# A change to a kernel

A Trainium2 kernel in Tile for eight cores. Each change is traced through the code before it is run; then its result is given, and at the end why.

## The inputs

From the reference program:

~~~python
kernel_name = 'mk_macaron_d1_jaxref_r8_aa2826'
_drawn_inputs = setup_float32
def setup_float32(seed: int=0):
    np.random.seed(seed)
    _w = jnp.asarray
    def _L0_attn_setup():
        import jax, jax.numpy as jnp
        import numpy as np
        from math import sqrt
        ROPE_BASE = 6000.0
        def _rope_tables(seq_len, rope_dim, dtype):
            inv_freq = 1.0 / ROPE_BASE ** (jnp.arange(0, rope_dim, 2, dtype=jnp.float32) / rope_dim)
            t = jnp.arange(seq_len, dtype=jnp.float32)
            freqs = jnp.outer(t, inv_freq)
            emb = jnp.concatenate([freqs, freqs], axis=-1)
            return (jnp.cos(emb).astype(dtype), jnp.sin(emb).astype(dtype))
        def _rotate_half(x):
            x1, x2 = jnp.split(x, 2, axis=-1)
            return jnp.concatenate([-x2, x1], axis=-1)
        key = jax.random.key(0)
        k1, k2, k3 = jax.random.split(key, 3)
        B, S, D = (2, 256, 128)
        H, DK = (16, 64)
        x = jax.random.normal(k1, (B, S, D), dtype=jnp.float32)
        W_qkv = jax.random.normal(k2, (3, H, DK, D), dtype=jnp.float32) * 0.02
        W_o = jax.random.normal(k3, (D, H * DK), dtype=jnp.float32) * 0.02
        return {'x': x, 'W_qkv': W_qkv, 'W_o': W_o}
    _L0_attn_in = _L0_attn_setup()
    def _L0_ffn_setup():
        import jax, jax.numpy as jnp
        import numpy as np
        B, S, D, H, DOUT, E, K = (4, 256, 128, 128, 128, 8, 2)
        key = jax.random.key(0)
        k1, k2, k3, k4 = jax.random.split(key, 4)
        x = jax.random.normal(k1, (B, S, D), dtype=jnp.float32)
        Wr = jax.random.normal(k2, (D, E), dtype=jnp.float32) * 0.02
        Wi = jax.random.normal(k3, (E, D, H), dtype=jnp.float32) * 0.02
        Wo = jax.random.normal(k4, (E, H, DOUT), dtype=jnp.float32) * 0.02
        return {'x': x, 'Wr': Wr, 'Wi': Wi, 'Wo': Wo}
    _L0_ffn_in = _L0_ffn_setup()
    _d = {'L0_attn_x': _L0_attn_in['x'], 'L0_attn_W_qkv': _L0_attn_in['W_qkv'], 'L0_attn_W_o': _L0_attn_in['W_o'], 'L0_ffn_Wr': _L0_ffn_in['Wr'], 'L0_ffn_Wi': _L0_ffn_in['Wi'], 'L0_ffn_Wo': _L0_ffn_in['Wo']}
    _x0 = _d['L0_attn_x']
    _d['L0_attn_x'] = jax.random.normal(jax.random.fold_in(jax.random.key(0), 1), (16, 512, 128), dtype=_x0.dtype)
    del _x0
    return _d
def setup_float32(seed=0):
    import zlib
    import numpy as np
    out = dict(_drawn_inputs(seed))
    spreads = {}
    factors = {'L0_attn_W_qkv': 3.395,
     'L0_attn_W_o': 3.444,
     'L0_ffn_Wr': 5.525,
     'L0_ffn_Wi': 4.832,
     'L0_ffn_Wo': 4.82}
    for name, (base, spread) in spreads.items():
        noise = np.random.default_rng([zlib.crc32(name.encode()), seed]).standard_normal(out[name].shape)
        drawn = base * np.exp(spread * noise) if base else spread * noise
        out[name] = jnp.asarray(drawn.astype(out[name].dtype))
    for name, factor in factors.items():
        out[name] = (out[name] * factor).astype(out[name].dtype)
    return out
def setup_inputs():
    return {k: jnp.asarray(v).astype(jnp.bfloat16) for k, v in setup_float32(0).items()}
~~~

## The kernel

This version passes the check below.

~~~python
import ml_dtypes
import numpy as np
import concourse.bass as bass
import concourse.tile as tile
from concourse import mybir
BF = mybir.dt.bfloat16
F32 = mybir.dt.float32
ACTF = mybir.ActivationFunctionType
ALU = mybir.AluOpType
AX = mybir.AxisListType
S = 512
D = 128
H = 16
DK = 64
E = 8
B = 2
NU = 4
UT = 256
ROPE_BASE = 6000.0
HP = {'OMq', 'OT', 'LTx', 'OM', 'OTq', 'LTs'}
W = (9,1,1,1,1,8,2,3)
SAFE = 1.0e-25
ENG = mybir.EngineType
KEEP = (1,0,0,0)
KEEPQ = (1,0)
def input_shard_spec():
    return {"L0_attn_x": (("core_a", "core_b", "hbm"), None, None)}
def _rope_table():
    rope_dim = DK // 2
    inv_freq = 1.0 / ROPE_BASE ** (np.arange(0, rope_dim, 2, dtype=np.float32) / rope_dim)
    t = np.arange(S, dtype=np.float32)
    freqs = np.outer(t, inv_freq).astype(np.float32)
    emb = np.concatenate([freqs, freqs], axis=-1)
    cos, sin = np.cos(emb).T, np.sin(emb).T.copy()
    sin[: rope_dim // 2] *= -1.0
    cos4, sin4 = np.tile(cos, (4, 1)), np.tile(sin, (4, 1))
    tab = np.zeros((128, 2, 2, UT), ml_dtypes.bfloat16)
    for hf in range(2):
        tab[:, hf, 0] = cos4[:, hf * UT : (hf + 1) * UT]
        tab[:, hf, 1] = sin4[:, hf * UT : (hf + 1) * UT]
    return tab.reshape(128, 4 * UT)
class K:
    def __init__(self, tc, ins, outs):
        self.tc, self.nc, self.ins, self.out = tc, tc.nc, ins, outs[0]
    def run(self):
        tc, nc = self.tc, self.nc
        nc.scalar.preload_act_table_set("natural_log_exp_and_others")
        with (
            tc.sbuf_pool(name="per", bufs=1) as per,
            tc.sbuf_pool(name="wk", bufs=2) as wk,
            tc.tile_pool(name="dr", bufs=1, space=bass.MemoryType.DRAM) as dr,
            tc.psum_pool(name="ps", bufs=2) as ps,
        ):
            self.per, self.wk, self.ps, self.dr = per, wk, ps, dr
            every = per.tile([128, NU, 8, 2 * D], BF, name="every")
            self.every = every
            self.flags = per.tile([128, 8, 1], F32, name="flags")
            with tc.collective(
                replica_groups=[list(range(8))],
                shared_outs=[every[:], self.flags[:]],
                sems=NU + 2,
            ) as cc:
                self.cc = cc
                self.loads()
                self.prologue()
                sched = self.schedule()
                n = 0
                while n < 40:
                    k = 2 if n < 12 else 1
                    if k == 2:
                        self.Aquad(n // 8, n % 8)
                    elif n < 24:
                        self.Apair(n // 8, n % 8)
                    else:
                        self.Aq(n // 8 - 3, n % 8)
                    for i in range(n, n + k):
                        for f, *a in sched.get(i, []):
                            if f.__name__ in HP:
                                with tc.high_priority():
                                    f(*a)
                            else:
                                f(*a)
                    n += k
                self.flushA()
                self.guard()
                self.OTq(1, 1)
                self.OMq(1)
                self.F2h(7, 1)
                c = self.ctx["F2", 7]
                self.ffn_router(c)
                self.products(c, 0, big=False, act=4)
                self.ffn_sum(c, 0, 1)
                self.sendq(1)
                for u in range(3):
                    cc.wait_inc(cc.sems[u], 16, acquire=[every[:, u]])
                for t in range(2):
                    cc.wait_inc(cc.sems[3 + t], 16, acquire=[every[:, 3, :, t * D : (t + 1) * D]])
            self.store()
            self.fallback()
    def store(self):
        nc = self.nc
        for u in range(NU):
            b, hf = u // 2, u % 2
            for t in range(2):
                dst = self.out.rearrange("(r b) (h t p) d -> b h t p r d", b=B, h=2, t=2)[b, hf, t]
                nc.sync.dma_start(out=dst, in_=self.every[:, u, :, t * D : (t + 1) * D])
    def guard(self):
        nc, wk = self.nc, self.wk
        rcs = self.rcs[:].rearrange("p u m a b -> p (u m a b)")
        chk = wk.tile([128, 128], F32, name="chk", bufs=1)
        ok = wk.tile([128, 1], F32, name="ok", bufs=1)
        self.okc = wk.tile([128, 1], F32, name="okc", bufs=1)
        ones = self.per.tile([128, 128], F32, name="ones")
        nc.gpsimd.memset(ones[:], 1.0)
        nc.vector.tensor_scalar(chk[:], rcs, SAFE, None, ALU.is_ge)
        nc.vector.scalar_tensor_tensor(chk[:], rcs, 1.0 / SAFE, chk[:], ALU.is_le, ALU.mult)
        nc.vector.tensor_reduce(ok[:], chk[:], axis=AX.X, op=ALU.min)
        p = self.ps.tile([128, 1], F32, name="ok_p", tag="o", bufs=2)
        nc.tensor.matmul(p[:], ones[:], ok[:], start=True, stop=True)
        nc.vector.tensor_copy(self.okc[:], p[:])
        self.cc.remote_dma_broadcast_einops(
            self.flags[:], self.okc[:], remote_sem=self.cc.sems[NU + 1], repeat="R p f -> S p R f"
        )
        self.cc.wait_inc(self.cc.sems[NU + 1], 16, acquire=[self.flags[:]])
        tot = wk.tile([128, 1], F32, name="tot", bufs=1)
        nc.vector.reduce_sum(tot[:], self.flags[:].rearrange("p r o -> p (r o)"), axis=AX.X)
        self.toti = wk.tile([128, 1], mybir.dt.int32, name="toti", bufs=1)
        nc.vector.tensor_copy(self.toti[:], tot[:])
    def fallback(self):
        nc, tc = self.nc, self.tc
        n_ok = nc.values_load(self.toti[0:1, 0:1], min_val=0, max_val=1024)
        with tc.If(n_ok < 1024):
            for u in range(NU):
                self.LTs(u)
                self.LTx(u)
                for g in range(4):
                    self.QKa(u, g)
                    self.QKn(u, g)
                if u % 2 == 1:
                    for v in (u - 1, u):
                        self.ats[v] = self.wk.tile([128, 2, H, DK], BF, name="at", bufs=3)
                        for h in range(H):
                            for qt in range(2):
                                self.attend(v, h, qt)
                        for k in range(4):
                            self.OT(v, k)
                        self.OM(v)
            with tc.collective(
                replica_groups=[list(range(8))], shared_outs=[self.every[:]], sems=NU
            ) as cc:
                self.cc = cc
                for u in range(NU):
                    self.F2h(2 * u, 2)
                    c = self.ctx["F2", 2 * u]
                    self.ffn_router(c)
                    for t in range(2):
                        self.products(c, t, big=False)
                    self.ffn_sum(c, 0, 2)
                    self.send(u)
                for u in range(NU):
                    cc.wait_inc(cc.sems[u], 16, acquire=[self.every[:, u]])
            self.store()
    def attend(self, u, h, qt):
        nc, wk = self.nc, self.wk
        b, nk = u // 2, 2 * (u % 2) + qt + 1
        i, j = h // 4, (h % 4) * 32
        s = self.s_ps([128, 4, 128], name="f_p")
        for kt in range(nk):
            for src in (self.rot, self.nop):
                nc.tensor.matmul(
                    s[:, kt],
                    src[u][j : j + 32, i, 0, qt * 128 : qt * 128 + 128],
                    src[2 * b + kt // 2][j : j + 32, i, 1, (kt % 2) * 128 : (kt % 2) * 128 + 128],
                    start=src is self.rot,
                    stop=src is self.nop,
                    tile_position=(j, 0),
                )
        sf = wk.tile([128, 4, 128], F32, name="sf", tag="yprod1", bufs=2)
        nc.scalar.activation(sf[:, 0:nk], s[:, 0:nk], ACTF.Copy, scale=0.125)
        nc.gpsimd.affine_select(
            sf[:, nk - 1], sf[:, nk - 1], [[-1, 128]], ALU.is_ge, -3.0e38, base=0, channel_multiplier=1
        )
        mx = wk.tile([128, 1], F32, name="fmx", bufs=2)
        nc.vector.tensor_reduce(
            mx[:], sf[:, 0:nk].rearrange("p a b -> p (a b)"), axis=AX.X, op=ALU.max
        )
        nc.vector.tensor_scalar(mx[:], mx[:], -1.0, None, ALU.mult)
        pe = wk.tile([128, 4, 128], BF, name="pe", tag="yprod2", bufs=8)
        nc.scalar.activation(pe[:, 0:nk], sf[:, 0:nk], ACTF.Exp, bias=mx[:])
        tp = self.w_ps([128, 4, 128], BF, name="ft_p")
        for kt in range(nk):
            nc.tensor.transpose(tp[:, kt], pe[:, kt], self.ident[:])
        pT = wk.tile([128, 4, 128], BF, name="pT", tag="yprod2", bufs=8)
        nc.vector.tensor_copy(pT[:, 0:nk], tp[:, 0:nk])
        o = self.ps.tile([128, DK + 1], F32, name="fo_p", tag="o", bufs=2)
        for kt in range(nk):
            nc.tensor.matmul(
                o[:], pT[:, kt], self.V[2 * b + kt // 2][:, kt % 2, h], start=kt == 0, stop=kt == nk - 1
            )
        rc = wk.tile([128, 1], F32, name="frc", bufs=2)
        nc.vector.reciprocal(rc[:], o[:, DK : DK + 1])
        nc.vector.tensor_scalar(self.ats[u][:, qt, h], o[:, 0:DK], rc[:], None, ALU.mult)
    def prologue(self):
        self.ctx = {}
        with self.tc.manual_schedule(engines={ENG.PE, ENG.Activation, ENG.DVE}):
            self.head()
    def head(self):
        nc, wk = self.nc, self.wk
        self.warm(W[0])
        xin = self.x[:].rearrange("p b t d -> p (b t) d")
        xTb = self.per.tile([128, 8, D], BF, name="xTb1")
        g = self.per.tile([128, 8, E], F32, name="g8")
        st = wk.tile([128, 8, 6], F32, name="bnst")
        mv = wk.tile([128, 8, 2], F32, name="bnmv")
        rs = self.per.tile([128, 8], F32, name="rs8")
        c = dict(nt=8, xin=xin, xTb=xTb, g=g, prods={}, xo=[x[:] for x in self.x1])
        self.ctx["F1"] = c
        cb = [None, None]
        def xt(b):
            p = self.w_ps([128, 4, D], BF, name="xT_p")
            for t in range(4 * b, 4 * b + 4):
                nc.tensor.transpose(p[:, t - 4 * b], xin[:, t], self.ident[:])
                nc.vector.bn_stats(st[:, t], xin[:, t])
            nc.scalar.copy(xTb[:, 4 * b : 4 * b + 4], p[:])
            for t in range(4 * b, 4 * b + 4):
                nc.vector.bn_aggr(mv[:, t], st[:, t])
        def logits(b):
            lp = self.ps.tile([128, 4, E], F32, name="lg_p", tag="o", bufs=2)
            for t in range(4 * b, 4 * b + 4):
                nc.tensor.matmul(lp[:, t - 4 * b], xTb[:, t], self.wrh[:], start=True, stop=False)
                nc.tensor.matmul(lp[:, t - 4 * b], xTb[:, t], self.wrl[:], start=False, stop=True)
            r = rs[:, 4 * b : 4 * b + 4]
            nc.scalar.activation(r, mv[:, 4 * b : 4 * b + 4, 1], ACTF.Ln, bias=self.eps[:])
            nc.scalar.activation(r, r, ACTF.Exp, scale=-0.5)
            lg = wk.tile([128, 4, E], F32, name="lg4")
            nc.vector.tensor_copy(lg[:], lp[:])
            cb[b] = dict(nt=4, lg=lg, rs=r, gout=g[:, 4 * b : 4 * b + 4])
        xt(0)
        self.weights_router()
        self.warm(W[1])
        logits(0)
        p = self.s_ps([128, E, D], name="wiT_p")
        wiT = self.per.tile([128, E, D], BF, name="wiT")
        for e in range(E):
            nc.tensor.matmul(p[:, e], self.wi[:, e], self.cent[:], start=True, stop=True)
        nc.scalar.copy(wiT[:, 0:4], p[:, 0:4])
        nc.scalar.copy(wiT[:, 4:8], p[:, 4:8])
        self.ffn_router(cb[0])
        xt(1)
        self.warm(W[2])
        self.wall = self.per.tile([128, E, D], BF, name="wall")
        q = self.s_ps([128, E, D], name="wall_p")
        for e in range(E):
            nc.tensor.matmul(q[:, e], wiT[:, e], self.wo[:, e], start=True, stop=True)
        nc.scalar.copy(self.wall[:, 0:4], q[:, 0:4])
        nc.scalar.copy(self.wall[:, 4:8], q[:, 4:8])
        self.warm(W[3])
        wq0 = self.transpose8(self.wq_raw[0], "wq_p")
        self.products(c, 0, big=True)
        self.products(c, 1, big=True, act=4)
        self.weights_qk(0, wq0)
        self.weights_qk(1)
        logits(1)
        self.warm(W[4])
        self.ffn_sum(c, 0, 2)
        self.warm(W[5])
        self.LTs(0)
        self.LTx(0)
        self.warm(W[6])
        self.QKa(0, 0, big=True)
        self.QKn(0, 0)
        self.weights_v()
        self.warm(W[7])
        self.ffn_router(cb[1])
        self.VV(0, 0)
        self.VV(0, 1)
    def schedule(self):
        QKa, QKn, V, relay = self.QKa, self.QKn, self.VV, self.relayout
        OT, OM, LTs, LTx = self.OT, self.OM, self.LTs, self.LTx
        c1 = self.ctx["F1"]
        d = {}
        def at(n, *steps):
            d.setdefault(n, []).extend(steps)
        def qk(u, g):
            QKa(u, g)
            QKn(u, g)
        def f1g(t):
            self.gated(c1, t)
            self.gated(c1, t + 1)
        def f1s1(t):
            self.ffn_sum(c1, t, 2)
        def f1s(t):
            self.ffn_sum2(c1, t, 2)
        def f2r(t0):
            self.ffn_router(self.ctx["F2", t0])
        def f2p(t0, t, act=0):
            self.products(self.ctx["F2", t0], t, big=False, act=act)
        def f2s(t0, t, n=2):
            self.ffn_sum(self.ctx["F2", t0], t, n)
        send, sendq = self.send, self.sendq
        F2h = self.F2h
        def f1p():
            self.products(c1, 2, big=False)
            self.products(c1, 3, big=False, act=4)
        at(0, (qk, 0, 1), (f1p,), (self.bcast_gates, c1, 4))
        at(1, (qk, 0, 2), (f1s1, 2), (LTs, 1))
        at(2, (LTx, 1), (qk, 0, 3), (relay, 0, 1), (f1g, 4))
        at(3, (qk, 1, 0), (f1s, 4))
        at(4, (V, 1, 0), (qk, 1, 1), (V, 1, 1), (LTs, 2))
        at(5, (qk, 1, 2), (f1g, 6))
        at(6, (qk, 1, 3), (relay, 1, 1), (f1s, 6))
        at(7, (LTx, 2), (LTs, 3), (self.weights_o,))
        at(8, (qk, 2, 0), (LTx, 3))
        at(9, (qk, 2, 1), (relay, 2, 0))
        at(9, (V, 2, 0), (V, 2, 1))
        at(10, (qk, 2, 2))
        at(11, (qk, 2, 3), (relay, 2, 1))
        at(12, (qk, 3, 0), (OT, 0, 0), (OT, 0, 1))
        at(13, (qk, 3, 1), (relay, 3, 0), (V, 3, 0))
        at(14, (qk, 3, 2), (V, 3, 1), (OT, 0, 2), (OT, 0, 3))
        at(15, (qk, 3, 3), (relay, 3, 1), (OM, 0))
        at(17, (OT, 1, 0), (OT, 1, 1))
        at(18, (OT, 1, 2), (OT, 1, 3), (OM, 1))
        at(19, (F2h, 0, 4))
        at(20, (f2r, 0))
        at(21, (f2p, 0, 0, 4))
        at(22, (f2p, 0, 1, 4))
        at(23, (f2s, 0, 0), (f2p, 0, 2, 4))
        at(24, (send, 0), (OT, 2, 0), (OT, 2, 1))
        at(25, (OT, 2, 2), (OT, 2, 3), (f2p, 0, 3, 4))
        at(26, (OM, 2))
        at(27, (f2s, 0, 2), (send, 1))
        at(32, (self.OTq, 0, 0))
        at(33, (self.OTq, 0, 1), (self.OMq, 0))
        at(33, (F2h, 4, 3))
        at(34, (f2r, 4))
        at(35, (f2p, 4, 0))
        at(36, (f2p, 4, 1), (f2p, 4, 2))
        at(37, (f2s, 4, 0), (send, 2))
        at(38, (f2s, 4, 2, 1), (sendq, 0), (self.OTq, 1, 0))
        return d
    def F2h(self, t0, nt):
        nc, wk = self.nc, self.wk
        xin = self.x2a[:, t0 : t0 + nt]
        p = self.w_ps([128, nt, D], name="xTf_p")
        for t in range(nt):
            nc.tensor.transpose(p[:, t], xin[:, t], self.identf[:])
        xTb = wk.tile([128, 4, D], BF, name="xTb")
        xTf = wk.tile([128, 4, D], F32, name="xTf")
        nc.scalar.copy(xTf[:, 0:nt], p[:])
        if nt == 1:
            nc.vector.tensor_copy(xTb[:, 0:nt], p[:])
        else:
            nc.gpsimd.tensor_copy(xTb[:, 0:nt], xTf[:, 0:nt])
        lp = self.w_ps([128, nt, E], name="lg_p")
        for t in range(nt):
            nc.tensor.matmul(lp[:, t], xTf[:, t], self.wrf[:], start=True, stop=True)
        mv, rs = self.stats([xin[:, t] for t in range(nt)], nt)
        lg = wk.tile([128, nt, E], F32, name=f"lg{nt}")
        nc.vector.tensor_copy(lg[:], lp[:])
        self.ctx["F2", t0] = dict(nt=nt, xin=xin, xTb=xTb, lg=lg, prods={}, rs=rs, t0=t0)
    def w_ps(self, shape, dt=F32, name="w"):
        return self.ps.tile(shape, dt, name=name, tag="w", bufs=2)
    def s_ps(self, shape, dt=F32, name="sb"):
        return self.ps.tile(shape, dt, name=name, tag="s", bufs=2)
    def loads(self):
        nc, per, ins = self.nc, self.per, self.ins
        self.x = per.tile([128, B, 4, D], BF, name="x")
        xin = ins["L0_attn_x"].rearrange("b (t p) d -> p b t d", p=128)
        nc.sync.dma_start(out=self.x[:, 0], in_=xin[:, 0])
        self.wr = per.tile([128, E], BF, name="wr")
        nc.sync.dma_start(out=self.wr[:], in_=ins["L0_ffn_Wr"][:, :])
        nc.sync.dma_start(out=self.x[:, 1], in_=xin[:, 1])
        self.wi = per.tile([128, E, D], BF, name="wi")
        nc.scalar.dma_start(out=self.wi[:], in_=ins["L0_ffn_Wi"].rearrange("e d h -> d e h"))
        self.wo = per.tile([128, E, D], BF, name="wo")
        nc.scalar.dma_start(out=self.wo[:], in_=ins["L0_ffn_Wo"].rearrange("e h d -> h e d"))
        self.wq_raw = [self.wk.tile([128, 8, D], BF, name="wq_raw", tag="xg", bufs=4) for _ in range(3)]
        wq = ins["L0_attn_W_qkv"].rearrange("q h (pl j) d -> (h pl) q j d", j=8)
        for q in range(2):
            nc.sync.dma_start(out=self.wq_raw[q][:], in_=wq[:, q])
        tab = nc.inline_tensor(_rope_table(), "rope_c")
        self.tab = per.tile([128, 2, 2, UT], BF, name="tab")
        nc.sync.dma_start(out=self.tab[:].rearrange("p a b c -> p (a b c)"), in_=tab[:, :])
        nc.sync.dma_start(out=self.wq_raw[2][:], in_=wq[:, 2])
        self.wout_raw = per.tile([128, 8, D], BF, name="wout_raw")
        nc.sync.dma_start(
            out=self.wout_raw[:], in_=ins["L0_attn_W_o"].rearrange("d (c k) -> d c k", c=8)
        )
        self.identf = per.tile([128, 128], F32, name="identf")
        nc.gpsimd.memset(self.identf[:], 1.0)
        nc.gpsimd.affine_select(
            self.identf[:], self.identf[:], [[1, 128]], ALU.is_equal, 0.0, base=0, channel_multiplier=-1
        )
        self.zero = per.tile([128, 512], BF, name="zero")
        nc.vector.memset(self.zero[:], 0.0)
        self.wm = self.ps.tile([128, 512], F32, name="warm_p", tag="o", bufs=2)
        self.ident = per.tile([128, 128], BF, name="ident")
        nc.vector.tensor_copy(self.ident[:], self.identf[:])
        self.cent = per.tile([128, 128], BF, name="cent")
        nc.vector.tensor_scalar(self.cent[:], self.identf[:], 1.0 / 128.0, None, ALU.subtract)
        self.x1 = [per.tile([128, 2, D], F32, name=f"x1_{u}") for u in range(NU)]
        self.x2a = per.tile([128, 2 * NU, D], F32, name="x2a")
        self.x2 = [self.x2a[:, 2 * u : 2 * u + 2] for u in range(NU)]
        self.resa = per.tile([128, 2 * NU, D], BF, name="resa")
        self.rcs = per.tile([128, NU, 8, 2, 2], F32, name="rcs")
        self.eps = per.tile([128, 1], F32, name="eps")
        nc.vector.memset(self.eps[:], 1e-5)
        self.rep = per.tile([128, 8, 8], F32, name="rep")
        nc.gpsimd.memset(self.rep[:], 3.0e38)
        self.rot, self.nop = {}, {}
        self.F = [per.tile([128, 8, 2, UT], BF, name=f"F{u}") for u in range(NU)]
        self.Z = [
            [self.dr.tile([2, 128, 2, 2 * UT], BF, name=f"Z{u}_{k}") for k in range(2)]
            for u in range(NU)
        ]
        self.V = [per.tile([128, 2, H, DK + 1], BF, name=f"V{u}") for u in range(NU)]
        for u in range(NU):
            nc.gpsimd.memset(self.V[u][:, :, :, DK : DK + 1], 1.0)
        self.xT, self.xh, self.ats, self.aT, self.res, self.pend = {}, {}, {}, {}, {}, []
        self.prevA = None
    def warm(self, n):
        for _ in range(n):
            self.nc.tensor.matmul(
                self.wm[:], self.zero[:, 0:128], self.zero[:], start=True, stop=True
            )
    def transpose8(self, src3, name):
        p = self.w_ps([128, 8, 128], BF, name=name)
        for i in range(8):
            self.nc.tensor.transpose(p[:, i], src3[:, i], self.ident[:])
        return p
    def weights_router(self):
        nc, per = self.nc, self.per
        p = self.w_ps([128, E], name="wr_p")
        nc.tensor.matmul(p[:], self.cent[:], self.wr[:], start=True, stop=True)
        self.wrf = per.tile([128, E], F32, name="wrf")
        nc.vector.tensor_copy(self.wrf[:], p[:])
        self.wrh = per.tile([128, E], BF, name="wrh")
        nc.vector.tensor_copy(self.wrh[:], self.wrf[:])
        self.wrl = per.tile([128, E], BF, name="wrl")
        nc.vector.tensor_tensor(self.wrl[:], self.wrf[:], self.wrh[:], ALU.subtract)
    def weights_qk(self, q, p=None):
        nc, per = self.nc, self.per
        if q == 0:
            self.wQ, self.wP = [], []
        if p is None:
            p = self.transpose8(self.wq_raw[q], "wq_p")
        w = per.tile([128, 2, H * 32], BF, name=f"wQ{q}")
        pv = p[:].rearrange("d j (h z l) -> d z j h l", z=2, l=4)
        for z in range(2):
            nc.scalar.copy(w[:, z].rearrange("d (h l j) -> d j h l", j=8, l=4), pv[:, z])
        wP = per.tile([128, H, 2, 16], BF, name=f"wP{q}")
        wv = w[:, 0].rearrange("d (h z k) -> d h z k", h=H, z=2)
        for z in range(2):
            nc.gpsimd.tensor_copy(wP[:, :, z], wv[:, :, 1 - z])
        self.wQ.append(w)
        self.wP.append(wP)
    def weights_v(self):
        p = self.transpose8(self.wq_raw[2], "wv_p")
        self.wV = self.per.tile([128, H * DK], BF, name="wV")
        self.nc.scalar.copy(self.wV[:].rearrange("d (p j) -> d j p", j=8), p[:])
    def weights_o(self):
        p = self.transpose8(self.wout_raw, "wout_p")
        self.wOT = self.per.tile([128, 8, D], BF, name="wOT")
        self.nc.scalar.copy(self.wOT[:], p[:])
    def stats(self, xt, nt):
        nc, wk = self.nc, self.wk
        st = wk.tile([128, 8, 6], F32, name="bnst")
        mv = wk.tile([128, 8, 2], F32, name="bnmv")
        rs = wk.tile([128, 8], F32, name="rs", bufs=4)
        for t in range(nt):
            nc.vector.bn_stats(st[:, t], xt[t])
        for t in range(nt):
            nc.vector.bn_aggr(mv[:, t], st[:, t])
        nc.scalar.activation(rs[:, 0:nt], mv[:, 0:nt, 1], ACTF.Ln, bias=self.eps[:])
        nc.scalar.activation(rs[:, 0:nt], rs[:, 0:nt], ACTF.Exp, scale=-0.5)
        return mv, rs
    def ffn_router(self, c):
        nc, wk = self.nc, self.wk
        nt, lg, rs = c["nt"], c["lg"], c["rs"]
        mx = wk.tile([128, nt, 8], F32, name=f"mx{nt}")
        for t in range(nt):
            nc.vector.max(mx[:, t], lg[:, t])
        ex = wk.tile([128, nt, E], F32, name=f"ex{nt}")
        nc.vector.tensor_tensor(
            ex[:], lg[:], mx[:, :, 0:1].to_broadcast([128, nt, E]), ALU.subtract
        )
        nc.vector.tensor_tensor(
            ex[:], ex[:], rs[:, 0:nt].unsqueeze(2).to_broadcast([128, nt, E]), ALU.mult
        )
        nc.scalar.activation(ex[:], ex[:], ACTF.Exp)
        nc.vector.tensor_copy(self.rep[:, 0:nt, 0:2], mx[:, :, 0:2])
        lr = wk.tile([128, nt, E], F32, name=f"lr{nt}")
        for t in range(nt):
            nc.vector.match_replace(lr[:, t], self.rep[:, t], lg[:, t], -3.0e38)
        g = c.get("gout")
        if g is None:
            c["g"] = g = wk.tile([128, nt, E], F32, name=f"g{nt}")[:]
        nc.vector.tensor_tensor(g, lg[:], lr[:], ALU.not_equal)
        nc.vector.tensor_tensor(g, g, ex[:], ALU.mult)
        sm = wk.tile([128, nt], F32, name=f"sm{nt}")
        nc.vector.reduce_sum(sm[:], ex[:], axis=AX.X)
        nc.vector.reciprocal(sm[:], sm[:])
        nc.vector.scalar_tensor_tensor(sm[:], sm[:], 0.5, rs[:, 0:nt], ALU.mult, ALU.mult)
        nc.vector.tensor_tensor(
            g, g, sm[:].unsqueeze(2).to_broadcast([128, nt, E]), ALU.mult
        )
    def products(self, c, t, big, act=0):
        nc, wk = self.nc, self.wk
        g, xTb = c["g"], c["xTb"]
        nq = 1 if big else 2
        ne = E // nq
        outp = []
        for q in range(nq):
            y = self.s_ps([128, E, D], name="yb_p") if big else self.w_ps([128, 4, D], name="y_p")
            for z in range(ne // 4):
                e0 = q * 4 + z * 4
                nc.tensor.matmul(
                    y[:, z * 4 : z * 4 + 4].rearrange("p e d -> p (e d)"),
                    xTb[:, t],
                    self.wall[:, e0 : e0 + 4].rearrange("p e d -> p (e d)"),
                    start=True,
                    stop=True,
                )
            pr = wk.tile([128, ne, D], BF, name="yprod%d" % nq, tag="yprod%d" % nq, bufs=2 if nq == 1 else 8)
            na = ne if (nq == 2 and q == 1 and act) else (act if nq == 1 else 0)
            for e in range(ne - na, ne):
                nc.scalar.activation(
                    pr[:, e], y[:, e], ACTF.Copy, scale=g[:, t, q * ne + e : q * ne + e + 1]
                )
            if na < ne:
                nc.vector.tensor_tensor(
                    pr[:, 0 : ne - na],
                    y[:, 0 : ne - na],
                    g[:, t, q * ne : q * ne + ne - na].unsqueeze(2).to_broadcast([128, ne - na, D]),
                    ALU.mult,
                )
            outp += [pr[:, e] for e in range(ne)]
        c["prods"][t] = outp
    def ffn_out(self, c, t0, n, o):
        if "xo" in c:
            dst = c["xo"][t0 // 2][:, 0:n]
        else:
            dst = self.resa[:, c["t0"] + t0 : c["t0"] + t0 + n]
        self.nc.vector.tensor_tensor(dst, c["xin"][:, t0 : t0 + n], o[:], ALU.add)
    def ffn_sum(self, c, t0, n):
        nc = self.nc
        o = self.w_ps([128, n, D], name="ffo_p")
        for t in range(n):
            for e in range(E):
                nc.tensor.matmul(
                    o[:, t], self.ident[:], c["prods"][t0 + t][e], start=e == 0, stop=e == E - 1
                )
        self.ffn_out(c, t0, n, o)
    def bcast_gates(self, c, t0=0):
        nc, wk = self.nc, self.wk
        nt = c["nt"]
        p = self.w_ps([nt * E, 128], name="gT_p")
        nc.tensor.transpose(p[:], c["g"][:].rearrange("p t e -> p (t e)"), self.identf[:])
        gT = wk.tile([nt * E, 128], BF, name=f"gT{nt}")
        nc.scalar.copy(gT[:], p[:])
        gd = self.dr.tile([nt * E, 128], BF, name="gd%d" % self.nc.next_id())
        nc.sync.dma_start(out=gd[:], in_=gT[:])
        c["gb"] = {}
        for t in range(t0, nt, 2):
            gb = wk.tile([128, 2 * E, 128], BF, name="gb")
            nc.sync.dma_start(
                out=gb[:].rearrange("p a b -> p (a b)"),
                in_=gd[t * E : (t + 2) * E]
                .rearrange("a b -> (a b)")
                .unsqueeze(0)
                .to_broadcast([128, 2 * E * 128]),
            )
            c["gb"][t] = gb[:, 0:E]
            c["gb"][t + 1] = gb[:, E : 2 * E]
    def gated(self, c, t):
        nc, wk = self.nc, self.wk
        xg = wk.tile([128, E, 128], BF, name="xg", tag="xg", bufs=4)
        nc.vector.tensor_tensor(
            xg[:],
            c["xTb"][:, t].unsqueeze(1).to_broadcast([128, E, 128]),
            c["gb"][t],
            ALU.mult,
        )
        c["prods"][t] = xg
    def ffn_sum2(self, c, t0, n):
        nc = self.nc
        o = self.w_ps([128, n, D], name="ffo_p")
        for t in range(n):
            for e in range(E):
                nc.tensor.matmul(
                    o[:, t], c["prods"][t0 + t][:, e], self.wall[:, e], start=e == 0, stop=e == E - 1
                )
        self.ffn_out(c, t0, n, o)
    def LTs(self, u):
        nc, wk = self.nc, self.wk
        xt = [self.x1[u][:, t] for t in range(2)]
        mv, rs = self.stats(xt, 2)
        xh = wk.tile([128, 2, D], BF, name="xhb")
        for t in range(2):
            eng = nc.vector
            eng.tensor_scalar(
                xh[:, t], xt[t], mv[:, t, 0:1], rs[:, t : t + 1], ALU.subtract, ALU.mult
            )
        self.xh[u] = xh
    def LTx(self, u):
        nc, wk = self.nc, self.wk
        xh = self.xh[u]
        p = self.w_ps([128, UT], BF, name="xbT_p")
        for t in range(2):
            nc.tensor.transpose(p[:, t * 128 : t * 128 + 128], xh[:, t], self.ident[:])
        self.xT[u] = wk.tile([128, UT], BF, name="xbT")
        nc.scalar.copy(self.xT[u][:], p[:])
    def QKa(self, u, i, big=False):
        nc, wk = self.nc, self.wk
        xT = self.xT[u]
        if i == 0:
            self.rot[u] = wk.tile([128, 4, 2, UT], BF, name="rot", bufs=3)
            self.nop[u] = wk.tile([128, 4, 2, UT], BF, name="nop", bufs=3)
        pr = wk.tile([128, 2, 2, UT], BF, name="qkprod", bufs=3)
        if big:
            rb = self.s_ps([128, 2, 2, UT], name="qrb_p")
        for q in range(2):
            r = rb[:, q] if big else self.w_ps([128, 2, UT], name="qr_p")
            nc.tensor.matmul(r[:, 0], self.wQ[q][:, 0, i * 128 : i * 128 + 128], xT[:], start=True, stop=True)
            nc.tensor.matmul(
                r[:, 1],
                self.wP[q][:, i * 4 : i * 4 + 4].rearrange("p a z b -> p (a z b)"),
                xT[:],
                start=True,
                stop=True,
            )
            if not big:
                nc.vector.tensor_tensor(pr[:, q], r[:], self.tab[:, u % 2], ALU.mult)
        if big:
            nc.vector.tensor_tensor(
                pr[:], rb[:], self.tab[:, u % 2].unsqueeze(1).to_broadcast([128, 2, 2, UT]), ALU.mult
            )
        eng = nc.vector if big else nc.gpsimd
        eng.tensor_tensor(self.rot[u][:, i], pr[:, :, 0], pr[:, :, 1], ALU.add)
    def QKn(self, u, i):
        n = self.w_ps([128, 2, UT], name="qn_p")
        for q in range(2):
            self.nc.tensor.matmul(
                n[:, q], self.wQ[q][:, 1, i * 128 : i * 128 + 128], self.xT[u][:], start=True, stop=True
            )
        self.nc.scalar.copy(self.nop[u][:, i], n[:])
    def relayout(self, u, k):
        nc = self.nc
        z = self.Z[u][k]
        for rn, src in enumerate((self.rot[u], self.nop[u])):
            nc.sync.dma_start(
                out=z[:, :, rn].rearrange("g w c -> w g c"),
                in_=src[:, 2 * k : 2 * k + 2].rearrange("w g q c -> w g (q c)"),
            )
        nc.sync.dma_start(
            out=self.F[u][:, 4 * k : 4 * k + 4].rearrange("w m q c -> w m (q c)"),
            in_=z[:].rearrange("g (j w) r c -> (w r) (g j) c", j=2),
        )
    def VV(self, u, t):
        nc = self.nc
        for q in range(2):
            v = self.w_ps([128, 8, DK], name="v_p")
            nc.tensor.matmul(
                v[:].rearrange("p a b -> p (a b)"),
                self.xT[u][:, t * 128 : t * 128 + 128],
                self.wV[:, q * 512 : q * 512 + 512],
                start=True,
                stop=True,
            )
            nc.scalar.copy(self.V[u][:, t, q * 8 : q * 8 + 8, 0:DK], v[:])
    def blocks(self, u):
        b, hf = u // 2, u % 2
        if u not in self.ats:
            self.ats[u] = self.wk.tile([128, 2, H, DK], BF, name="at", bufs=3)
        out = []
        if hf == 1:
            out.append([(2 * b, 0, 0, 256, 0), (2 * b, 1, 0, 256, 256)])
        out.append([(u, 0, 0, 256, 0), (u, 1, 128, 128, 256)])
        return out
    def expS(self, s, blk):
        w = blk[-1][3] + blk[-1][4]
        pt = self.wk.tile([128, 2, 512], BF, name="pt", bufs=6)
        self.nc.scalar.activation(pt[:, :, 0:w], s[:, :, 0:w], ACTF.Exp, scale=0.125)
        return pt
    def mask(self, pt):
        dg = pt[:].rearrange("p a (c k) -> p a c k", c=2)[:, :, :, 0:128]
        self.nc.gpsimd.affine_select(
            dg, dg, [[0, 2], [0, 2], [1, 128]], ALU.is_ge, 0.0, base=0, channel_multiplier=-1
        )
    def Aquad(self, u, m):
        nc = self.nc
        pts = ([], [])
        i = m // 2
        for bi, blk in enumerate(self.blocks(u)):
            ss = [self.s_ps([128, 2, 512], name="s_p") for _ in range(2)]
            for ku, kt, q0, n, off in blk:
                for src in (self.rot, self.nop):
                    for h in range(4):
                        j = h * 32
                        self.mmA(
                            ss[h // 2][:, h % 2, off : off + n],
                            src[ku][j : j + 32, i, 1, kt * 128 : kt * 128 + 128],
                            src[u][j : j + 32, i, 0, q0 : q0 + n],
                            start=src is self.rot,
                            stop=src is self.nop,
                            tile_position=(j, 0),
                        )
            for z in range(2):
                pts[z].append(self.expS(ss[z], blk))
            if bi == 0:
                self.flushA()
        for z in range(2):
            self.mask(pts[z][-1])
            self.pend.append((u, m + z, pts[z]))
    def Aq(self, qt, m):
        nc = self.nc
        if m == 0 and qt == 0:
            self.blocks(3)
        nk = 3 + qt
        s = self.s_ps([128, 2, 512], name="s_p")
        for kt in range(nk):
            ku = 2 + kt // 2
            for a in range(2):
                self.mmA(
                    s[:, a, kt * 128 : kt * 128 + 128],
                    self.F[ku][a * 64 : a * 64 + 64, m, 1, (kt % 2) * 128 : (kt % 2) * 128 + 128],
                    self.F[3][a * 64 : a * 64 + 64, m, 0, qt * 128 : qt * 128 + 128],
                    start=True,
                    stop=True,
                )
        pt = self.wk.tile([128, 2, 512], BF, name="pt", bufs=6)
        nc.scalar.activation(pt[:, :, 0 : nk * 128], s[:, :, 0 : nk * 128], ACTF.Exp, scale=0.125)
        dg = pt[:, :, nk * 128 - 128 : nk * 128]
        nc.gpsimd.affine_select(
            dg, dg, [[0, 2], [1, 128]], ALU.is_ge, 0.0, base=0, channel_multiplier=-1
        )
        self.flushA(1)
        self.pend.append((3, m, pt, qt))
    def flushq(self, m, pt, qt):
        nc, nk = self.nc, 3 + qt
        ob = self.ps.tile([128, 512], F32, name="o_p", tag="o", bufs=2)
        o = ob[:, 0 : 2 * (DK + 1)].rearrange("p (a c) -> p a c", a=2)
        for _ in range(KEEPQ[qt]):
            self.mmA(ob[:], self.zero[:, 0:128], self.zero[:], start=True, stop=True)
        for a in range(2):
            for kt in range(nk):
                self.mmA(
                    o[:, a],
                    pt[:, a, kt * 128 : kt * 128 + 128],
                    self.V[2 + kt // 2][:, kt % 2, 2 * m + a],
                    start=kt == 0,
                    stop=kt == nk - 1,
                )
        rc = self.rcs[:, 3, m, qt]
        nc.vector.reciprocal(rc, o[:, :, DK])
        nc.vector.tensor_tensor(
            self.ats[3][:, qt, 2 * m : 2 * m + 2, :],
            o[:, :, 0:DK],
            rc.unsqueeze(2).to_broadcast([128, 2, DK]),
            ALU.mult,
        )
    def Apair(self, u, m):
        nc = self.nc
        pts = []
        for blk in self.blocks(u):
            s = self.s_ps([128, 2, 512], name="s_p")
            for ku, kt, q0, n, off in blk:
                for a in range(2):
                    self.mmA(
                        s[:, a, off : off + n],
                        self.F[ku][a * 64 : a * 64 + 64, m, 1, kt * 128 : kt * 128 + 128],
                        self.F[u][a * 64 : a * 64 + 64, m, 0, q0 : q0 + n],
                        start=True,
                        stop=True,
                    )
            pts.append(self.expS(s, blk))
        self.mask(pts[-1])
        self.flushA(1 if u % 2 == 0 else 0)
        self.pend.append((u, m, pts))
    def flushA(self, keep=0):
        while len(self.pend) > keep:
            p = self.pend.pop(0)
            if len(p) == 4:
                self.flushq(*p[1:])
            else:
                self.flush1(*p)
    def mmA(self, *args, **kw):
        ins = self.nc.tensor.matmul(*args, **kw)
        if self.prevA is not None:
            self.tc.add_manual_dep(
                ins.ins,
                self.prevA.name,
                mybir.DependencyInfo(mybir.DependencyClass.NoSync, mybir.DependencyReason.DATA),
                reason="attention order",
            )
        self.prevA = ins.ins
    def flush1(self, u, m, pts):
        nc, wk, ps = self.nc, self.wk, self.ps
        b, hf = u // 2, u % 2
        ob = ps.tile([128, 512], F32, name="o_p", tag="o", bufs=2)
        o = ob[:, 0 : 4 * (DK + 1)].rearrange("p (a b c) -> p a b c", a=2, b=2)
        for _ in range(KEEP[u]):
            self.mmA(ob[:], self.zero[:, 0:128], pts[0][:, :, 0:256], start=True, stop=True)
        for qt in range(2):
            for a in range(2):
                mm = []
                if hf == 1:
                    mm += [(2 * b, 0, pts[0][:, a, qt * 128 : qt * 128 + 128])]
                    mm += [(2 * b, 1, pts[0][:, a, 256 + qt * 128 : 256 + qt * 128 + 128])]
                mm += [(u, 0, pts[-1][:, a, qt * 128 : qt * 128 + 128])]
                if qt == 1:
                    mm += [(u, 1, pts[-1][:, a, 256:384])]
                for k, (ku, kt, l) in enumerate(mm):
                    self.mmA(
                        o[:, qt, a], l, self.V[ku][:, kt, 2 * m + a], start=k == 0, stop=k == len(mm) - 1
                    )
        rc = self.rcs[:, u, m]
        nc.vector.reciprocal(rc, o[:, :, :, DK])
        nc.vector.tensor_tensor(
            self.ats[u][:, :, 2 * m : 2 * m + 2, :],
            o[:, :, :, 0:DK],
            rc.unsqueeze(3).to_broadcast([128, 2, 2, DK]),
            ALU.mult,
        )
    def OT(self, u, g):
        nc = self.nc
        at = self.ats[u]
        if g == 0:
            self.aT[u] = self.wk.tile([128, 8, UT], BF, name="aT")
        p = self.w_ps([128, 2, UT], BF, name="aT_p")
        for c in range(2):
            m = g * 2 + c
            for t in range(2):
                nc.tensor.transpose(
                    p[:, c, t * 128 : t * 128 + 128],
                    at[:, t, 2 * m : 2 * m + 2].rearrange("p a k -> p (a k)"),
                    self.ident[:],
                )
        if u == 3 and g > 0:
            nc.scalar.copy(self.aT[u][:, g * 2 : g * 2 + 2], p[:])
        else:
            nc.vector.tensor_copy(self.aT[u][:, g * 2 : g * 2 + 2], p[:])
    def OTq(self, t, g):
        nc = self.nc
        at = self.ats[3]
        if t == 0 and g == 0:
            self.aT[3] = self.wk.tile([128, 8, UT], BF, name="aT")
        p = self.w_ps([128, 4, 128], BF, name="aT_p")
        for c in range(4):
            m = g * 4 + c
            nc.tensor.transpose(
                p[:, c], at[:, t, 2 * m : 2 * m + 2].rearrange("p a k -> p (a k)"), self.ident[:]
            )
        nc.vector.tensor_copy(self.aT[3][:, g * 4 : g * 4 + 4, t * 128 : t * 128 + 128], p[:])
    def OMq(self, t):
        nc, aT = self.nc, self.aT[3]
        o = self.w_ps([128, D], name="wo_p")
        for c in range(8):
            nc.tensor.matmul(
                o[:], aT[:, c, t * 128 : t * 128 + 128], self.wOT[:, c], start=c == 0, stop=c == 7
            )
        nc.vector.tensor_tensor(self.x2[3][:, t], self.x1[3][:, t], o[:], ALU.add)
    def OM(self, u):
        nc, aT = self.nc, self.aT[u]
        o = self.w_ps([128, 2, D], name="wo_p")
        for t in range(2):
            for c in range(8):
                nc.tensor.matmul(
                    o[:, t], aT[:, c, t * 128 : t * 128 + 128], self.wOT[:, c], start=c == 0, stop=c == 7
                )
        nc.vector.tensor_tensor(self.x2[u], self.x1[u][:], o[:], ALU.add)
    def sendq(self, t):
        self.cc.remote_dma_broadcast_einops(
            self.every[:, 3, :, t * D : (t + 1) * D],
            self.resa[:, 6 + t],
            remote_sem=self.cc.sems[3 + t],
            repeat="R p f -> S p R f",
        )
    def send(self, u):
        self.cc.remote_dma_broadcast_einops(
            self.every[:, u],
            self.resa[:, 2 * u : 2 * u + 2].rearrange("p t d -> p (t d)"),
            remote_sem=self.cc.sems[u],
            repeat="R p f -> S p R f",
        )
def kernel(tc: tile.TileContext, ins: dict, outs: list) -> None:
    K(tc, ins, outs).run()
~~~

## The check

Each version is built for the chip and then run in the instruction-level simulator with its race detector on. The run must end, and the outputs must be finite and agree with the reference within bounds. A version can fail by a data race, a semaphore race, a deadlock, NaN or inf, wrong values, a read of memory that it has not written, or a refusal by the build. The simulator fills memory that was never written with NaN and refuses most reads of bytes that still belong to an earlier tile. Tile gives a tile its slot at its first write; tiles of one tag take their slots in the order in which the code first writes them, while other ready work may be reordered; a deadlock over slots is found when the kernel is built.

## Change 1, to the kernel above

~~~diff
--- before.py
+++ after.py
@@ -87,7 +87,12 @@
                 self.OMq(1)
                 self.F2h(7, 1)
                 c = self.ctx["F2", 7]
+                c4 = self.ctx["F2", 4]
+                self.ffn_sum2(c4, 0, 2)
+                self.send(2)
                 self.ffn_router(c)
+                self.ffn_sum2(c4, 2, 1)
+                self.sendq(0)
                 self.products(c, 0, big=False, act=4)
                 self.ffn_sum(c, 0, 1)
                 self.sendq(1)
@@ -213,7 +218,7 @@
         st = wk.tile([128, 8, 6], F32, name="bnst")
         mv = wk.tile([128, 8, 2], F32, name="bnmv")
         rs = self.per.tile([128, 8], F32, name="rs8")
-        c = dict(nt=8, xin=xin, xTb=xTb, g=g, prods={}, xo=[x[:] for x in self.x1])
+        c = dict(nt=8, xin=xin, xTb=xTb, g=g[:], prods={}, xo=[x[:] for x in self.x1])
         self.ctx["F1"] = c
         cb = [None, None]
         def xt(b):
@@ -293,10 +298,12 @@
             self.ffn_sum2(c1, t, 2)
         def f2r(t0):
             self.ffn_router(self.ctx["F2", t0])
-        def f2p(t0, t, act=0):
-            self.products(self.ctx["F2", t0], t, big=False, act=act)
+        def f2b(t0):
+            self.bcast_gates(self.ctx["F2", t0])
+        def f2g(t0, t):
+            self.gated(self.ctx["F2", t0], t)
         def f2s(t0, t, n=2):
-            self.ffn_sum(self.ctx["F2", t0], t, n)
+            self.ffn_sum2(self.ctx["F2", t0], t, n)
         send, sendq = self.send, self.sendq
         F2h = self.F2h
         def f1p():
@@ -323,21 +330,20 @@
         at(18, (OT, 1, 2), (OT, 1, 3), (OM, 1))
         at(19, (F2h, 0, 4))
         at(20, (f2r, 0))
-        at(21, (f2p, 0, 0, 4))
-        at(22, (f2p, 0, 1, 4))
-        at(23, (f2s, 0, 0), (f2p, 0, 2, 4))
-        at(24, (send, 0), (OT, 2, 0), (OT, 2, 1))
-        at(25, (OT, 2, 2), (OT, 2, 3), (f2p, 0, 3, 4))
+        at(21, (f2b, 0))
+        at(24, (OT, 2, 0), (OT, 2, 1))
+        at(25, (OT, 2, 2), (OT, 2, 3))
         at(26, (OM, 2))
-        at(27, (f2s, 0, 2), (send, 1))
+        at(27, (f2g, 0, 0), (f2g, 0, 1))
+        at(28, (f2s, 0, 0), (send, 0))
+        at(29, (f2g, 0, 2), (f2g, 0, 3))
+        at(30, (f2s, 0, 2), (send, 1))
         at(32, (self.OTq, 0, 0))
         at(33, (self.OTq, 0, 1), (self.OMq, 0))
         at(33, (F2h, 4, 3))
         at(34, (f2r, 4))
-        at(35, (f2p, 4, 0))
-        at(36, (f2p, 4, 1), (f2p, 4, 2))
-        at(37, (f2s, 4, 0), (send, 2))
-        at(38, (f2s, 4, 2, 1), (sendq, 0), (self.OTq, 1, 0))
+        at(35, (f2b, 4))
+        at(38, (f2g, 4, 0), (f2g, 4, 1), (f2g, 4, 2), (self.OTq, 1, 0))
         return d
     def F2h(self, t0, nt):
         nc, wk = self.nc, self.wk
@@ -556,20 +562,21 @@
         nc, wk = self.nc, self.wk
         nt = c["nt"]
         p = self.w_ps([nt * E, 128], name="gT_p")
-        nc.tensor.transpose(p[:], c["g"][:].rearrange("p t e -> p (t e)"), self.identf[:])
+        nc.tensor.transpose(p[:], c["g"].rearrange("p t e -> p (t e)"), self.identf[:])
         gT = wk.tile([nt * E, 128], BF, name=f"gT{nt}")
         nc.scalar.copy(gT[:], p[:])
         gd = self.dr.tile([nt * E, 128], BF, name="gd%d" % self.nc.next_id())
         nc.sync.dma_start(out=gd[:], in_=gT[:])
         c["gb"] = {}
         for t in range(t0, nt, 2):
-            gb = wk.tile([128, 2 * E, 128], BF, name="gb")
+            k = min(2, nt - t)
+            gb = wk.tile([128, 2 * E, 128], BF, name="gb", bufs=3)
             nc.sync.dma_start(
-                out=gb[:].rearrange("p a b -> p (a b)"),
-                in_=gd[t * E : (t + 2) * E]
+                out=gb[:, 0 : k * E].rearrange("p a b -> p (a b)"),
+                in_=gd[t * E : (t + k) * E]
                 .rearrange("a b -> (a b)")
                 .unsqueeze(0)
-                .to_broadcast([128, 2 * E * 128]),
+                .to_broadcast([128, k * E * 128]),
             )
             c["gb"][t] = gb[:, 0:E]
             c["gb"][t + 1] = gb[:, E : 2 * E]
~~~

### Trace

**1. The hunks.**
- `run`: `ffn_sum2(c4, 0, 2)`, `send(2)`, `ffn_sum2(c4, 2, 1)` and `sendq(0)` now come after `F2h(7, 1)`. They touch PSUM tag w, `resa`, and sems 2 and 3.
- `head`: the context holds `g[:]` in place of the tile.
- `schedule` closures: `f2b` and `f2g` replace `f2p`; `f2s` calls `ffn_sum2`.
- `schedule` table: F2 products give way to broadcast gates (21, 35), gating (27, 29, 38) and sums (28, 30). Tags xg, gb, gT4 and gT3 are touched.
- `bcast_gates`: `c["g"].rearrange`, a tail of `k` tiles, and `gb` with `bufs=3`.

**2. Operand `g`.** Does every context hand `bcast_gates` something with `rearrange`? F1 holds `g[:]`. F2 gets `wk.tile(...)[:]` in `ffn_router` through `c["g"] = g = ...[:]`. `products` only indexes `g[:, t, ...]`, legal on a view too. `f2b 0` at 21 follows `f2r 0` at 20; `f2b 4` at 35 follows `f2r 4` at 34. The name exists before each read.

**3. Transpose and tail.** For nt=4 the PSUM tile is [32,128] fp32, 512 B per partition; for nt=3 it is [24,128]. Both fit one 2 KiB bank, and input and identity are fp32. The ScalarE copy casts into bf16 SBUF, then sync DMAs go to `gd` and back.
Trips for nt=4: t=0, k=2, rows 0..15; t=2, k=2, rows 16..31. For nt=3: t=0, rows 0..15; t=2, k=1, rows 16..23, writing `gb[:, 0:8]`. Is the unwritten `gb[:, 8:16]` read? It is named as `c["gb"][3]`, but `f2g` for context 4 takes only t=0, 1, 2. Nothing reads it. The DRAM write and read of `gd` are tile accesses, so Tile orders them.

**4. Slots of gb and xg.** gb first writes in order: F1 t=4, F1 t=6, F2/0 t=0, F2/0 t=2, F2/4 t=0, F2/4 t=2. With three slots, the fourth needs F1 t=4 released (`f1g 4` at n=2), the fifth needs F1 t=6 released (n=5), and the sixth needs F2/0 t=0 released (27). All those readers are emitted earlier.
xg: three `wq_raw`, four F1 tiles, four F2/0 tiles, three F2/4 tiles, over four slots. The F2/0 tiles at 27 and 29 reuse F1 slots whose sums are at 3 and 6. The F2/4 tiles at 38 reuse slots read by sums at 28 and 30. No cycle appears.

**5. Stale xTb?** xTb has two slots: F2/0, F2/4, F2/7. The third write reuses F2/0's slot, last read by `f2g 0, 3` at 29, before `F2h(7, 1)`. F2/4's slot holds through 38. Released in time.

**6. Sums and sends.** `ffn_sum2` indexes `c["prods"][t][:, e]`. For c4 those entries are xg tiles [128,8,128] written at 38, so the stationary [128,128] and `wall[:, e]` moving operand are legal. Context 7 and the fallback still use `products` with `ffn_sum`, where list entries fit `[e]`.
`ffn_out` writes `resa[:, 4:6]` for c4 (0, 2), then `resa[:, 6]` for (2, 1). `send(2)` reads 4:6; `sendq(0)` reads 6. Context 0 writes 0:2 before `send(0)` and 2:4 before `send(1)`. Each of sems 0..4 still has one broadcast and one wait of 16. Every wait remains at the end, after all sends, so the move leaves no wait without its increment.

**7. Arithmetic.** The new route multiplies x by the gate in bf16 and sums over experts through `wall`; F1 tiles 4 to 7 already take that route. x is centred through `wall`, as in `products`. The meaning is equal; only rounding differs.

**8. SBUF space, fixed tiles.** `gb` gains a slot of 16·128·2 = 4096 B per partition, and gT4 and gT3 are new tags at 2·256 B each. Growth is 5120 B. Does it fit? Bytes per partition for `per`, with small tiles rounded to 32:
- every 16384, flags 32, x 2048, wr 32, wi and wo 4096, tab 2048, wout_raw 2048: 26688.
- identf 512, zero 1024, ident and cent 512, x1 4096, x2a 4096, resa 2048, rcs 512, eps 32, rep 256: 39776.
- F 4·8192, V 4·4160: 89184.
- xTb1 2048, g8 256, rs8 32, wiT and wall 4096, the three router weights 96: 95712.
- wQ 4096, wP 2048, wV and wOT 4096, ones 512: 106464.

**9. SBUF space, work tags before the change.**
- guard tiles 640, yprod1 4096, fmx and frc 128, yprod2 8192, xg 8192: 21248.
- bnst 384, bnmv 128, rs 128; lg, mx, ex, lr, g for nt 4, 3, 2, 1: 5·640 = 3200; sm 256: 25344.
- xTb 2048, xTf 4096, xhb 1024, xbT 1024: 33536.
- rot and nop 24576, qkprod 6144, at 12288, pt 12288, aT 8192: 97024.
- gb 8192, gT8 512: 105728.

Total before: 212192. The Trainium skill's SBUF page gives 224 KiB active less 16 KiB of descriptor scratch, about 208 KiB usable, which is 212992. The passing version fits with 800 B spare.

**10. After the change.** Do removed uses free a tag? yprod2 stays: `f1p`, the final `products` and the fallback use it with `bufs=8`. yprod1 stays for the prologue's big products and `sf`. No tag disappears. The new total is 212192 + 5120 = 217312, over 212992 by 4320 B. The third gb slot alone (4096) exceeds the 800 B margin; the two gT tags alone (1024) do as well. The rounding assumption cannot absorb this: without it, only a few hundred bytes of small tiles shrink.

**11. Weighing.** Data flow, slots, semaphores and shapes hold. The one fault found is space: the pools ask for about 4.2 KiB more per partition than is usable, and allocation comes before any run. The remaining doubt is the word "about" on the usable size. The forecast is a refusal by the build for lack of SBUF space.

Verdict before the run: the build refuses it (chance of passing: 27 in 100).

### Result

The version was refused by the build.

~~~text
ValueError: Not enough space for pool "wk" with 108.25 kb per partition, max_allocated=0 in MemoryType.SB. There was 103.875 kb per partition left
Pool allocated at kernel.py:59
~~~

## Trying a fix

Steps 8 to 10 found it: `wk` asks 108.25 kb (110848 B, step 9's 105728 plus 5120) against 103.875 kb (106368 B), 4480 B over. The third `gb` slot is unneeded by step 4's release order, and each `gT` tag is written once, so one slot suffices.

~~~diff
--- before.py
+++ after.py
@@ -564,5 +564,5 @@
         p = self.w_ps([nt * E, 128], name="gT_p")
         nc.tensor.transpose(p[:], c["g"].rearrange("p t e -> p (t e)"), self.identf[:])
-        gT = wk.tile([nt * E, 128], BF, name=f"gT{nt}")
+        gT = wk.tile([nt * E, 128], BF, name=f"gT{nt}", bufs=1)
         nc.scalar.copy(gT[:], p[:])
         gd = self.dr.tile([nt * E, 128], BF, name="gd%d" % self.nc.next_id())
@@ -571,5 +571,5 @@
         for t in range(t0, nt, 2):
             k = min(2, nt - t)
-            gb = wk.tile([128, 2 * E, 128], BF, name="gb", bufs=3)
+            gb = wk.tile([128, 2 * E, 128], BF, name="gb")
             nc.sync.dma_start(
                 out=gb[:, 0 : k * E].rearrange("p a b -> p (a b)"),
~~~

Two `gb` slots save 4096 B and single `gT` slots save 768 B, so `wk` asks 105984 B, or 103.5 kb, leaving 384 B. Each `bcast_gates` call fills at most two `gb` tiles, and the previous context's gating is emitted before the next call, so no slot cycle is expected. The remaining risk is a fault never reached before: bf16 gate rounding in F2 or the moved sums and sends. Chance of passing: 88 in 100.

The patched version passed the check.

The run confirms that the pools now fit and that the moved sums and sends pass the check; the patched version was not run on a chip. The patch cures the fault for the check. It gives up the third `gb` slot, and any overlap that slot allowed. Neither hunk was run alone, but `gb` at two slots would still be 384 B over by the count. Another place to save is tag `yprod2`, with eight slots of 1024 B.

## Why change 1 failed

The deciding rule is that every SBUF pool must fit whole in what is left per partition, and a pool's size is the sum, over its tags, of slots times the padded largest tile. That the pool must fit in what is left comes from the message; the sizing by tag gives the message's total for "wk" to the byte. The Trainium skill's SBUF page gives the frame, 224 KiB less 16 KiB of scratch. Before the change, two `gb` slots and `gT8` as the only gT tag left 640 B spare.

On a chip. The build refuses this version, so no program exists and nothing reaches a chip.

The trace in hindsight. The forecast of a refusal was right. Step 10 decided it, on the sums of steps 8 and 9; the total for "wk" equals the message's to the byte.

Step 9, "The passing version fits with 800 B spare", is false: 106368 − 105728 = 640 B. Step 10, "by 4320 B", its "800 B margin" and step 11's "about 4.2 KiB" carry the same slip: the shortfall is 4480 B, which is 4.375 KiB. The fixed tiles printed add up to 106464 B, so 160 B of the assumed 212992 B are missing: either something the printed lines do not show takes them, or the usable size is that much smaller.

The refusal shows that the word "about" in the usable size left no room for this version. In step 6, "Every wait remains at the end, after all sends" holds for sems 0 to 4 only: the wait of `guard` on `sems[NU + 1]` stands before the moved sends. It follows its own broadcast, so no wait lacks its increment. Each single growth, 4096 B and 1024 B, does exceed 640 B, as argued. The patched version's pass bears out the data flow, slots, semaphores and shapes of steps 2 to 7 as far as the check reaches, with `gb` at two slots in place of the three of step 4.

To carry over. When a change adds slots or new tag names to a nearly full SBUF pool, sum every tag's slots times padded size before and after, including tags that an f-string name creates for each new shape, and credit a removed use only where the tag itself, its declared slots or the size of its largest tile really goes down.
